# A change to a kernel

A Trainium2 kernel in Tile for eight cores. Each change is traced through the code before it is run; then its result is given, and at the end why.

## The inputs

From the reference program:

~~~python
kernel_name = 'mk_flamingo_gated_d1_seqx_r2_d42bd2'
~~~

The reference program's inputs, by name, type and shape, before any split over the cores:

~~~text
x: bfloat16 [8, 224, 512]
ctx_1024: bfloat16 [8, 750, 512]
g_xattn: bfloat16 [1]
g_ffn: bfloat16 [1]
L0_xattn_Wq: bfloat16 [512, 512]
L0_xattn_Wkv: bfloat16 [512, 1024]
L0_xattn_Wout: bfloat16 [512, 512]
L0_xattn_gm: bfloat16 [512]
L0_xattn_bm: bfloat16 [512]
L0_xattn_gl: bfloat16 [512]
L0_xattn_bl: bfloat16 [512]
L0_ffn_W_fc: bfloat16 [2048, 512]
L0_ffn_W_proj: bfloat16 [512, 2048]
~~~

## The kernel

This version passes the check below. Lines that stand in the diff are not repeated here, as marked.

~~~python
# ... lines 1 to 5 stand in the diff
ALU = mybir.AluOpType
ACTF = mybir.ActivationFunctionType
# ... lines 8 to 18 stand in the diff
    core = ("core_a", "core_b", "hbm")
# ... lines 20 to 27 stand in the diff
    def count(y):
        mem, n = f(0.0), 0
        for _ in range(5):
            reset = f(1.0) if mem - f(1.0) > 0 else f(0.0)
            mem = f(f(f(0.9) * mem) + y) - reset * f(1.0)
            n += int(mem - f(1.0) > 0)
        return n
    out = []
    for k in range(5):
        lo, hi = f(0.0), f(4.0)
        while True:
            mid = f((np.float64(lo) + np.float64(hi)) / 2)
            if mid == lo or mid == hi:
                break
            if count(mid) <= k:
                lo = mid
            else:
# ... lines 45 to 277 stand in the diff
~~~

## The check

Each version is built for the chip and then run in the instruction-level simulator with its race detector on. The run must end, and the outputs must be finite and agree with the reference within bounds. A version can fail by a data race, a semaphore race, a deadlock, NaN or inf, wrong values, a read of memory that it has not written, or a refusal by the build. The simulator fills memory that was never written with NaN and refuses most reads of bytes that still belong to an earlier tile. Tile gives a tile its slot at its first write; tiles of one tag take their slots in the order in which the code first writes them, while other ready work may be reordered; a deadlock over slots is found when the kernel is built.

## Change 1, to the kernel above

~~~diff
--- before.py
+++ after.py
@@ -1,5 +1,6 @@
 import numpy as np
 from concourse import mybir
+from concourse.libnrt import PhysicalAddress, get_dma_mask_from_physical, logical_to_physical_core_id
 F32 = mybir.dt.float32
 F16 = mybir.dt.float16
 BF16 = mybir.dt.bfloat16
@@ -8,11 +9,10 @@
 AX = mybir.AxisListType
 B, NQ, NC, D = 8, 224, 750, 512
 NK = NC + NQ
-NKP = 976
-KH = 487
-JT, JW = 8, 122
+JT = 8
+LASTK = NK - 7 * 128
 H, DH = 8, 64
-IT, IW = 2, 112
+QO, QW = (0, 128), (128, 96)
 FF = 2048
 EPS = 1e-5
 def input_shard_spec():
@@ -20,8 +20,6 @@
     return {
         "x": (core, None, None),
         "ctx_1024": (core, None, None),
-        "L0_ffn_W_fc": (core, None),
-        "L0_ffn_W_proj": (None, core),
     }
 def _spike_thresholds():
     f = np.float32
@@ -45,233 +43,414 @@
                 hi = mid
         out.append(float(lo))
     return out
+ORDER = """
+    warm st0 gm st1 r0 sx r1 cn0 st23 tc01 tc00 ec03 cn1 rx ec01 ec02:D tc11 ec00:D tc10 ec13:D ec12 v0
+    st45 r23 ec11 ec10 v1 lat r45 gl cn2 tl0 ev1 cn3 tl1 el1:D tc21 wf3 el0 cn4 tc20 cn5 el3 el2:D tc31
+    ec23 ec22:D tc30 ec21:D ec33 ec20:D ka1 ec31 ec32:D wf2 ec30:D kb1 kc1 q0 ek1:D wp2 q1 eq0:D s11
+    eq1:D wp1 ka0 mx110 kb0 kc0 mx111 ex110 wf0 ex111 s10 mx100 ek0 ka2 wp3 kb2 mx101 ex100 kc2 ex101 s00
+    wf1 mx000 ek2 ka3 kb3 mx001 ex000 kc3 tp10 ex001 s21 mx210 ek3 tp11 s01 mx211 ex210 wp0 mx010 ex211
+    v2 mx011 ex010 v3 tp21 ex011 s31 mx310 ev3 v4 tp01 mx311 ex310 v5 tp00 ex311 s20 ev5 mx200 v6 tp31
+    mx201 ex200 v7 evx s30 ev7:D ex201 mx300 tp20 pv21 mx301 pv01 ex300 pv31 ex301 pv11 no11 pv00 no01
+    tp30 pv10 pot1 eo1:D no00 wo1 pv20 x11 sf1 pv30 rf1 no10 pot0 xn1 eo0:D xt1 wo0 et1:D fc01 x10 fc11
+    sf0 re01 fc21 sq01 rf0 re11 sq11 fc31 re21 xn0 py00 sq21 re31 xt0 py01 sq31 et0 py02 py03 fc20 lg0
+    fc00 re20 sq20 py13 re00 fc10 lg1 py23 re10 sq00 fc30 lg2 pa0 re30 py33 sq30 sq10 pa1 lg3 pa2 pa3 pb0
+    lfa pb1 pb2 pb3 lfb
+"""
 def kernel(tc, ins, outs):
     nc = tc.nc
     x_d = ins["x"][0]
     ctx_d = ins["ctx_1024"][0]
     out_d = outs[0]
     thr = _spike_thresholds()
+    ET = mybir.EngineType
+    V, S, G, T = nc.vector, nc.scalar, nc.gpsimd, nc.tensor
     import contextlib
     with contextlib.ExitStack() as st:
         cp = st.enter_context(tc.sbuf_pool(name="const", bufs=1))
         wk = st.enter_context(tc.sbuf_pool(name="work", bufs=1))
-        ps = st.enter_context(tc.psum_pool(name="ps", bufs=2))
-        xin = cp.tile([IW, IT, D], BF16, name="xin")
-        for t in range(IT):
-            nc.sync.dma_start(out=xin[:, t, :], in_=x_d[t * IW:(t + 1) * IW, :])
+        ps = st.enter_context(tc.psum_pool(name="ps", bufs=1))
+        def psum(shape, dt, name):
+            return ps.tile(shape, dt, name=name, tag="U", bufs=4)
+        xin = cp.tile([128, 2, D], BF16, name="xin")
         cin = cp.tile([128, 6, D], BF16, name="cin")
-        for t in range(6):
-            r = min(128, NC - t * 128)
-            nc.sync.dma_start(out=cin[:r, t, :], in_=ctx_d[t * 128:t * 128 + r, :])
         gb = cp.tile([128, 4, 4], BF16, name="gb")
-        for i, k in enumerate(["gm", "bm", "gl", "bl"]):
+        gates = cp.tile([128, 2], BF16, name="gates")
+        wq = cp.tile([128, 4, D], BF16, name="wq")
+        wk_ = cp.tile([128, 4, D], BF16, name="wk_")
+        wv = cp.tile([128, 4, D], BF16, name="wv")
+        wout = cp.tile([128, 4, D], BF16, name="wout")
+        wfcT = cp.tile([128, 4, FF], BF16, name="wfcT")
+        wpjT = cp.tile([128, FF // 128, D], BF16, name="wpjT")
+        kv_r = ins["L0_xattn_Wkv"].rearrange("(c p) e -> p c e", p=128)
+        def load_vec(i, k):
             nc.scalar.dma_start(out=gb[:, i, :], in_=ins["L0_xattn_" + k].rearrange("(c p) -> p c", p=128))
-        gates = cp.tile([128, 2], BF16, name="gates")
-        nc.scalar.dma_start(out=gates[:, 0:1], in_=ins["g_xattn"].rearrange("(a b) -> a b", a=1).broadcast_to((128, 1)))
-        nc.scalar.dma_start(out=gates[:, 1:2], in_=ins["g_ffn"].rearrange("(a b) -> a b", a=1).broadcast_to((128, 1)))
-        wq = cp.tile([128, 4, D], BF16, name="wq")
-        nc.scalar.dma_start(out=wq[:], in_=ins["L0_xattn_Wq"].rearrange("(c p) e -> p c e", p=128))
-        wfc = cp.tile([128, 2, D], BF16, name="wfc")
-        nc.scalar.dma_start(out=wfc[:], in_=ins["L0_ffn_W_fc"].rearrange("(t p) d -> p t d", p=128))
-        wpj = cp.tile([128, 4, 256], BF16, name="wpj")
-        nc.scalar.dma_start(out=wpj[:], in_=ins["L0_ffn_W_proj"].rearrange("(c p) f -> p c f", p=128))
-        wkv = cp.tile([128, 4, 2 * D], BF16, name="wkv")
-        nc.scalar.dma_start(out=wkv[:], in_=ins["L0_xattn_Wkv"].rearrange("(c p) e -> p c e", p=128))
-        wout = cp.tile([128, 4, D], BF16, name="wout")
-        nc.scalar.dma_start(out=wout[:], in_=ins["L0_xattn_Wout"].rearrange("(c p) e -> p c e", p=128))
+        nc.sync.dma_start(out=cin[:, 0, :], in_=ctx_d[0:128, :])
+        load_vec(0, "gm")
+        nc.sync.dma_start(out=cin[:, 1, :], in_=ctx_d[128:256, :])
+        load_vec(1, "bm")
+        nc.sync.dma_start(out=xin[:, 0, :], in_=x_d[0:128, :])
+        nc.sync.dma_start(out=xin[:96, 1, :], in_=x_d[128:224, :])
+        nc.sync.dma_start(out=cin[:, 2:4, :], in_=ctx_d[256:512, :].rearrange("(t p) d -> p t d", p=128))
+        nc.sync.dma_start(out=wv[:], in_=kv_r[:, :, D:2 * D])
+        nc.sync.dma_start(out=cin[:, 4, :], in_=ctx_d[512:640, :])
+        nc.sync.dma_start(out=cin[:110, 5, :], in_=ctx_d[640:750, :])
+        nc.sync.dma_start(out=wk_[:], in_=kv_r[:, :, 0:D])
+        nc.sync.dma_start(out=wq[:], in_=ins["L0_xattn_Wq"].rearrange("(c p) e -> p c e", p=128))
+        nc.sync.dma_start(out=gates[:, 0:1], in_=ins["g_xattn"].rearrange("(a b) -> a b", a=1).broadcast_to((128, 1)))
+        nc.sync.dma_start(out=gates[:, 1:2], in_=ins["g_ffn"].rearrange("(a b) -> a b", a=1).broadcast_to((128, 1)))
+        nc.sync.dma_start(out=wout[:], in_=ins["L0_xattn_Wout"].rearrange("(c p) e -> p c e", p=128))
         ident = cp.tile([128, 128], F16, name="ident")
-        nc.gpsimd.memset(ident[:], 1.0)
-        nc.gpsimd.affine_select(out=ident[:], in_=ident[:], compare_op=ALU.is_equal, fill=0.0, base=0,
-                                pattern=[[-1, 128]], channel_multiplier=1)
-        identb = cp.tile([128, 128], BF16, name="identb")
-        nc.gpsimd.tensor_copy(identb[:], ident[:])
-        sel = cp.tile([8, 8, DH], F16, name="sel")
-        nc.gpsimd.memset(sel[:], 1.0)
-        nc.gpsimd.affine_select(out=sel[:], in_=sel[:], compare_op=ALU.is_equal, fill=0.0, base=0,
-                                pattern=[[-1, 8], [0, DH]], channel_multiplier=1)
-        mhalf = cp.tile([128, 8], F32, name="mhalf")
-        nc.gpsimd.memset(mhalf[:], -0.5)
-        gbf = cp.tile([128, 4, 4], F32, name="gbf")
-        nc.gpsimd.tensor_copy(gbf[:], gb[:])
+        G.memset(ident[:], 1.0)
+        G.affine_select(out=ident[:], in_=ident[:], compare_op=ALU.is_equal, fill=0.0, base=0,
+                        pattern=[[-1, 128]], channel_multiplier=1)
+        mhalf = cp.tile([128, 2], F32, name="mhalf")
+        G.memset(mhalf[:], -0.5)
+        mv = {}
+        for n, w in (("0", 1), ("1", 1), ("23", 2), ("45", 2)):
+            mv[n] = wk.tile([128, w, 2], F32, name="mv" + n)
+            G.memset(mv[n][:], 1.0)
+        xs = wk.tile([128, 2, 2], F32, name="xs")
+        G.memset(xs[:], float(D))
+        mvf = [wk.tile([128, 2], F32, name=f"mvf{it}") for it in range(2)]
+        G.memset(mvf[1][:], 1.0)
+        kT = cp.tile([128, 4, NK], F16, name="kT")
+        v = cp.tile([128, JT, H, DH + 1], F16, name="v")
+        G.memset(v[:, :, :, DH:DH + 1], 1.0)
+        pexp = [cp.tile([128, 2, 1024], F16, name=f"pexp{i}") for i in range(4)]
+        for t_ in pexp:
+            G.memset(t_[:, :, NK:1024], 0.0)
+        pT = [[cp.tile([128, 2 * JT * QW[it] + 128 - QW[it]], F16, name=f"pT{it}_{p_}") for p_ in range(4)]
+              for it in range(2)]
+        for p_ in range(4):
+            G.memset(pT[1][p_][:, 2 * 768:2 * 768 + 32], 0.0)
+        negm = [cp.tile([128, H], F32, name=f"negm{it}") for it in range(2)]
+        gbt = cp.tile([128, 4, 4], F32, name="gbt")
+        lat = wk.tile([128, 2, D], F16, name="lat")
+        junk = wk.tile([128, D], BF16, name="junk")
+        lnT = cp.tile([128, 4, NK], F16, name="lnT")
+        cn = wk.tile([128, 6, D], F16, name="cn")
+        qT = cp.tile([128, 4, NQ], F16, name="qT")
         tg = cp.tile([128, 2], F32, name="tg")
-        nc.scalar.activation(tg[:], gates[:], ACTF.Tanh)
         tg5 = cp.tile([128, 1], F32, name="tg5")
-        nc.gpsimd.tensor_scalar(tg5[:], tg[:, 1:2], 0.2, None, ALU.mult)
-        wmine = cp.tile([128, 2048], BF16, name="wmine")
-        pw = ps.tile([128, 4, 256], BF16, name="pw", tag="mm")
-        for c in range(4):
+        o16 = [cp.tile([128, H, DH], F16, name=f"o16_{it}") for it in range(2)]
+        oT = [wk.tile([128, 4, QW[it]], F16, name=f"oT{it}") for it in range(2)]
+        x1 = [cp.tile([128, D], F32, name=f"x1_{it}") for it in range(2)]
+        xn = [cp.tile([128, D], F16, name=f"xn{it}") for it in range(2)]
+        xnT = [cp.tile([128, 4, QW[it]], F16, name=f"xnT{it}") for it in range(2)]
+        hT = [cp.tile([128, 16, QW[it]], BF16, name=f"hT{it}") for it in range(2)]
+        xout = [cp.tile([128, D], BF16, name=f"xout{it}") for it in range(2)]
+        rs_ = {}
+        pt = {}
+        CT = {0: ("0", 0), 1: ("1", 0), 2: ("23", 0), 3: ("23", 1), 4: ("45", 0), 5: ("45", 1)}
+        GR = [[0], [1], [2, 3], [4, 5]]
+        def rows(k):
+            return min(128, NC - k * 128)
+        def copy(dve, dst, src):
+            if dve:
+                V.tensor_copy(dst, src)
+            else:
+                S.activation(dst, src, ACTF.Copy)
+        def affine(dve, dst, src, i, c):
+            if dve:
+                V.tensor_scalar(dst, src, gbt[:, i, c:c + 1], gbt[:, i + 1, c:c + 1], ALU.mult, ALU.add)
+            else:
+                S.activation(dst, src, ACTF.Identity, scale=gbt[:, i, c:c + 1], bias=gbt[:, i + 1, c:c + 1])
+        def warm(n):
+            p = psum([128, 512], F32, "pwarm")
+            for _ in range(n):
+                T.matmul(p[:, 0:128], lhsT=ident[:], rhs=ident[:], start=True, stop=True)
+        def stats(*jobs):
+            s6 = []
+            for m, src, r in jobs:
+                s6.append(wk.tile([128, 6], F32, name=f"s6_{len(names)}"))
+                names.append(0)
+                V.bn_stats(s6[-1][:r], src)
+            for (m, src, r), s_ in zip(jobs, s6):
+                V.bn_aggr(m, s_[:r])
+        names = []
+        def rstd(name, var, w):
+            r = wk.tile([128, w], F32, name="r" + name)
+            G.tensor_scalar(r[:], var, 1.0, EPS, ALU.mult, ALU.add)
+            G.tensor_tensor(r[:], r[:], mhalf[:, 0:w], ALU.pow)
+            rs_[name] = r
+        def st_(a, dve):
+            stats(*[(mv[a][:rows(k), CT[k][1], :], cin[:rows(k), k, :], rows(k)) for k in map(int, a)])
+        def sx(a, dve):
             for t in range(2):
-                nc.tensor.transpose(pw[:, c, t * 128:(t + 1) * 128], wfc[:, t, c * 128:(c + 1) * 128], identb[:])
-        nc.vector.tensor_copy(wmine[:, 0:1024], pw[:].rearrange("p a b -> p (a b)"))
-        pw2 = ps.tile([128, 2, 512], BF16, name="pw2", tag="mm")
-        for t in range(2):
+                w = QW[t]
+                S.activation(junk[:w], xin[:w, t, :], ACTF.Copy, accum_out=xs[:w, 0, t:t + 1])
+                S.activation(junk[:w], xin[:w, t, :], ACTF.Square, accum_out=xs[:w, 1, t:t + 1])
+        def rx(a, dve):
+            nm = wk.tile([128, 2], F32, name="nmx")
+            m2 = wk.tile([128, 2], F32, name="m2x")
+            r = wk.tile([128, 2], F32, name="rx")
+            G.tensor_scalar(nm[:], xs[:, 0, :], -1.0 / D, 0.0, ALU.mult, ALU.add)
+            G.tensor_scalar(r[:], xs[:, 1, :], (1.0 + EPS) / D, EPS * EPS, ALU.mult, ALU.add)
+            G.tensor_scalar(m2[:], nm[:], 1.0 + EPS, 0.0, ALU.mult, ALU.add)
+            G.tensor_tensor(m2[:], m2[:], nm[:], ALU.mult)
+            G.tensor_tensor(r[:], r[:], m2[:], ALU.subtract)
+            G.tensor_tensor(r[:], r[:], mhalf[:], ALU.pow)
+            rs_["x"], rs_["nmx"] = r, nm
+        def r_(a, dve):
+            if a[0] == "f":
+                rstd(a, mvf[int(a[1])][:, 1:2], 1)
+            else:
+                rstd(a, mv[a][:, :, 1], len(a))
+        def lat_(a, dve):
+            for t in range(2):
+                V.tensor_scalar(lat[:QW[t], t, :], xin[:QW[t], t, :], rs_["nmx"][:QW[t], t:t + 1], rs_["x"][:QW[t], t:t + 1],
+                                ALU.add, ALU.mult)
+        def cn_(a, dve):
+            k = int(a)
+            m, t = CT[k]
+            rr = rows(k)
+            V.tensor_scalar(cn[:rr, k, :], cin[:rr, k, :], mv[m][:rr, t, 0:1], rs_[m][:rr, t:t + 1], ALU.subtract, ALU.mult)
+        def gm(a, dve):
+            V.tensor_copy(gbt[:, 0:2, :], gb[:, 0:2, :])
+        def gl(a, dve):
+            V.tensor_copy(gbt[:, 2:4, :], gb[:, 2:4, :])
+        def tl(a, dve):
+            p = pt["tl" + a] = psum([128, 2, NQ], F16, "plt")
+            for cc in range(2):
+                c = 2 * int(a) + cc
+                for t in range(2):
+                    T.transpose(p[:, cc, QO[t]:QO[t] + QW[t]], lat[:QW[t], t, c * 128:(c + 1) * 128], ident[:QW[t], :QW[t]])
+        def el(a, dve):
+            c = int(a)
+            affine(dve, lnT[:, c, NC:NK], pt[f"tl{c // 2}"][:, c % 2, :], 2, c)
+        def tc_(a, dve):
+            g, c2 = int(a[0]), int(a[1])
+            p = pt["tc" + a] = psum([128, 2, 256], F16, "pct")
+            for cc in range(2):
+                c, n = 2 * c2 + cc, 0
+                for k in GR[g]:
+                    rr = rows(k)
+                    T.transpose(p[:, cc, n:n + rr], cn[:rr, k, c * 128:(c + 1) * 128], ident[:rr, :rr])
+                    n += rr
+        def ec(a, dve):
+            g, c = int(a[0]), int(a[1])
+            n, o = sum(rows(k) for k in GR[g]), GR[g][0] * 128
+            affine(dve, lnT[:, c, o:o + n], pt[f"tc{g}{c // 2}"][:, c % 2, :n], 0, c)
+        def q_(a, dve):
+            p = pt["q" + a] = psum([128, 2, 512], F32, "pq")
+            for mm_ in range(2):
+                m = int(a) * 2 + mm_
+                for c in range(4):
+                    T.matmul(p[:, mm_, 0:NQ], lhsT=wq[:, c, m * 128:(m + 1) * 128], rhs=lnT[:, c, NC:NK],
+                             start=(c == 0), stop=(c == 3))
+        def eq(a, dve):
+            m = 2 * int(a)
+            if dve:
+                V.tensor_scalar(qT[:, m:m + 2, :], pt["q" + a][:, :, 0:NQ], 8.0, None, ALU.mult)
+            else:
+                S.activation(qT[:, m:m + 2, :], pt["q" + a][:, :, 0:NQ], ACTF.Copy, scale=8.0)
+        def k_(part, m, dve):
+            if part == 0:
+                pt[f"k{m}"] = psum([128, 1024], F32, "pk")
+            a, b = ((0, 256), (256, 512), (512, NK))[part]
             for c in range(4):
-                nc.tensor.transpose(pw2[:, t, c * 128:(c + 1) * 128], wpj[:, c, t * 128:(t + 1) * 128], identb[:])
-        nc.vector.tensor_copy(wmine[:, 1024:2048], pw2[:].rearrange("p a b -> p (a b)"))
-        wall = cp.tile([128, 8, 2048], BF16, name="wall")
-        with tc.collective(replica_groups=[list(range(8))], shared_outs=[wall[:]], sems=1) as cc:
-            (recv,) = cc.sems
-            inc = cc.remote_dma_broadcast_einops(wall[:], wmine[:], remote_sem=recv, repeat="R p f -> S p R f")
-            cc.wait_inc(recv, inc, acquire=[wall[:]])
-        lnT = cp.tile([128, 4, NKP], F16, name="lnT")
-        nc.gpsimd.memset(lnT[:, :, NK:NKP], 0.0)
-        def stats(src, rows, name):
-            s6 = wk.tile([128, 6], F32, name="s6" + name)
-            nc.vector.bn_stats(s6[:rows], src)
-            mv = wk.tile([128, 2], F32, name="mv" + name)
-            nc.vector.bn_aggr(mv[:rows], s6[:rows])
-            return mv
-        def rstd(mv, rows, a, b, name):
-            r = wk.tile([128, 1], F32, name="r" + name)
-            nc.gpsimd.tensor_scalar(r[:rows], mv[:rows, 1:2], a, b, ALU.mult, ALU.add)
-            nc.gpsimd.tensor_tensor(r[:rows], r[:rows], mhalf[:rows, 0:1], ALU.pow)
-            return r
-        lat = wk.tile([128, IT, D], F16, name="lat")
-        for t in range(IT):
-            mv = stats(xin[:, t, :], IW, f"x{t}")
-            r = rstd(mv, IW, 1.0 + EPS, EPS * EPS, f"x{t}")
-            nc.vector.tensor_scalar(lat[:IW, t, :], xin[:, t, :], mv[:IW, 0:1], r[:IW], ALU.subtract, ALU.mult)
-        for c in range(4):
-            p = ps.tile([128, NQ], F16, name="plt", tag="mm")
-            for t in range(IT):
-                nc.tensor.transpose(p[:, t * IW:(t + 1) * IW], lat[:IW, t, c * 128:(c + 1) * 128], ident[:IW, :IW])
-            nc.vector.tensor_scalar(lnT[:, c, NC:NK], p[:], gbf[:, 2, c:c + 1], gbf[:, 3, c:c + 1], ALU.mult, ALU.add)
-        qT = cp.tile([128, 4, NQ], F16, name="qT")
-        for m2 in range(2):
-            p = ps.tile([128, 2, NQ], F32, name="pq", tag="mm")
-            for mm in range(2):
-                m = m2 * 2 + mm
+                T.matmul(pt[f"k{m}"][:, a:b], lhsT=wk_[:, c, m * 128:(m + 1) * 128], rhs=lnT[:, c, a:b],
+                         start=(c == 0), stop=(c == 3))
+        def ek(a, dve):
+            copy(dve, kT[:, int(a), :], pt["k" + a][:, 0:NK])
+        def v_(a, dve):
+            j = int(a)
+            if j % 2 == 0:
+                pt[f"v{j // 2}"] = psum([128, 2, 512], F32, "pv")
+            kw = 128 if j < 7 else LASTK
+            for c in range(4):
+                T.matmul(pt[f"v{j // 2}"][:kw, j % 2, :], lhsT=lnT[:, c, j * 128:j * 128 + kw], rhs=wv[:, c, :],
+                         start=(c == 0), stop=(c == 3))
+        def ev(a, dve):
+            p = pt["v3" if a == "x" else f"v{int(a) // 2}"]
+            if a in "x7":
+                j = 6 if a == "x" else 7
+                kw = 128 if j < 7 else LASTK
+                copy(dve, v[:kw, j, :, 0:DH], p[:kw, j - 6, :].rearrange("p (h d) -> p h d", h=H))
+            else:
+                j = int(a) - 1
+                copy(dve, v[:, j:j + 2, :, 0:DH], p[:].rearrange("p j (h d) -> p j h d", h=H))
+        unit = []
+        def s_(a, dve):
+            pr, it = int(a[0]), int(a[1])
+            w = QW[it]
+            pt["pe" + a] = pexp[len(unit) % 4]
+            unit.append(a)
+            s = [psum([128, 1024], F32, "s") for _ in range(2)]
+            for lo, hi in ((0, 512), (512, NK)):
+                for hh in range(2):
+                    hb = hh * DH
+                    T.matmul(s[hh][:w, lo:hi], lhsT=qT[hb:hb + DH, pr, QO[it]:QO[it] + w],
+                             rhs=kT[hb:hb + DH, pr, lo:hi], start=True, stop=True)
+            pt["s" + a] = s
+        def mx(a, dve):
+            pr, it, hh = map(int, a)
+            w, h = QW[it], 2 * pr + hh
+            V.tensor_reduce(negm[it][:w, h:h + 1], pt["s" + a[:2]][hh][:w, 0:NK], axis=AX.X, op=ALU.max, negate=True)
+        def ex(a, dve):
+            pr, it, hh = map(int, a)
+            w, h = QW[it], 2 * pr + hh
+            S.activation(pt["pe" + a[:2]][:w, hh, 0:NK], pt["s" + a[:2]][hh][:w, 0:NK], ACTF.Exp, bias=negm[it][:w, h:h + 1])
+        def tp(a, dve):
+            pr, it = int(a[0]), int(a[1])
+            w = QW[it]
+            nc.sync.dma_start_transpose(out=pT[it][pr][:, 0:2 * JT * w].rearrange("p (j q) -> p j q", j=2 * JT),
+                                        in_=pt["pe" + a][:w].rearrange("p a b -> p (a b)"))
+        def wf(a, dve):
+            i = int(a)
+            nc.sync.dma_start_transpose(out=wfcT[:, :, i * 512:(i + 1) * 512], in_=ins["L0_ffn_W_fc"][i * 512:(i + 1) * 512, :])
+        def wp(a, dve):
+            i = int(a)
+            nc.sync.dma_start_transpose(out=wpjT[:, 4 * i:4 * i + 4, :], in_=ins["L0_ffn_W_proj"][:, i * 512:(i + 1) * 512])
+        def pv(a, dve):
+            pr, it = int(a[0]), int(a[1])
+            w = QW[it]
+            if pr % 2 == 0:
+                pt[f"o{pr // 2}{it}"] = psum([128, 4, DH + 1], F32, "po")
+            po = pt[f"o{pr // 2}{it}"]
+            for hh in range(2):
+                for j in range(JT):
+                    kw = 128 if j < 7 else LASTK
+                    T.matmul(po[:, pr % 2 * 2 + hh, :], lhsT=pT[it][pr][:kw, (hh * JT + j) * w:(hh * JT + j) * w + 128],
+                             rhs=v[:kw, j, 2 * pr + hh, :], start=(j == 0), stop=(j == JT - 1))
+        def no(a, dve):
+            g, it = int(a[0]), int(a[1])
+            w, po = QW[it], pt["o" + a]
+            rs = wk.tile([128, 4], F32, name=f"rs{a}")
+            V.reciprocal(rs[:w], po[:w, :, DH])
+            V.tensor_tensor(o16[it][:w, 4 * g:4 * g + 4, :], po[:w, :, 0:DH],
+                            rs[:w].unsqueeze(2).broadcast_to((w, 4, DH)), ALU.mult)
+        def pot(a, dve):
+            it = int(a)
+            w = QW[it]
+            p = pt["pot" + a] = psum([128, 4, w], F16, "pot")
+            for c in range(4):
+                T.transpose(p[:, c, :], o16[it][:w, 2 * c:2 * c + 2, :].rearrange("p a b -> p (a b)"), ident[:w, :w])
+        def eo(a, dve):
+            copy(dve, oT[int(a)][:], pt["pot" + a][:])
+        def wo(a, dve):
+            it = int(a)
+            p = pt["wo" + a] = psum([128, D], F32, "pa")
+            for c in range(4):
+                T.matmul(p[:QW[it]], lhsT=oT[it][:, c, :], rhs=wout[:, c, :], start=(c == 0), stop=(c == 3))
+        def x1_(a, dve):
+            it = int(a)
+            w = QW[it]
+            V.scalar_tensor_tensor(x1[it][:w], pt["wo" + a][:w], tg[:w, 0:1], xin[:w, it, :], ALU.mult, ALU.add)
+        def sf(a, dve):
+            it = int(a)
+            stats((mvf[it][:QW[it]], x1[it][:QW[it]], QW[it]))
+        def xn_(a, dve):
+            it = int(a)
+            w = QW[it]
+            V.tensor_scalar(xn[it][:w], x1[it][:w], mvf[it][:w, 0:1], rs_["f" + a][:w], ALU.subtract, ALU.mult)
+        def xt(a, dve):
+            it = int(a)
+            w = QW[it]
+            p = pt["xt" + a] = psum([128, 4, w], F16, "pxt")
+            for c in range(4):
+                T.transpose(p[:, c, :], xn[it][:w, c * 128:(c + 1) * 128], ident[:w, :w])
+        def et(a, dve):
+            copy(dve, xnT[int(a)][:], pt["xt" + a][:])
+        def fc(a, dve):
+            q, it = int(a[0]), int(a[1])
+            p = pt["fc" + a] = psum([128, 4, 128], F32, "pf")
+            for k in range(4):
+                f = q * 4 + k
                 for c in range(4):
-                    nc.tensor.matmul(p[:, mm, :], lhsT=wq[:, c, m * 128:(m + 1) * 128], rhs=lnT[:, c, NC:NK],
-                                     start=(c == 0), stop=(c == 3))
-            nc.scalar.activation(qT[:, m2 * 2:m2 * 2 + 2, :], p[:], ACTF.Copy, scale=8.0)
-        cn = wk.tile([128, 6, D], F16, name="cn")
-        for t in range(6):
-            rr = min(128, NC - t * 128)
-            mv = stats(cin[:rr, t, :], rr, f"c{t}")
-            r = rstd(mv, rr, 1.0, EPS, f"c{t}")
-            nc.vector.tensor_scalar(cn[:rr, t, :], cin[:rr, t, :], mv[:rr, 0:1], r[:rr], ALU.subtract, ALU.mult)
-        for g in range(2):
-            for c in range(4):
-                p = ps.tile([128, 384], F16, name="pct", tag="mm")
-                n = 0
-                for t in range(3 * g, 3 * g + 3):
-                    rr = min(128, NC - t * 128)
-                    nc.tensor.transpose(p[:, n:n + rr], cn[:rr, t, c * 128:(c + 1) * 128], ident[:rr, :rr])
-                    n += rr
-                dst = lnT[:, c, g * 384:g * 384 + n]
-                if c % 2:
-                    nc.scalar.activation(dst, p[:, :n], ACTF.Identity, scale=gbf[:, 0, c:c + 1], bias=gbf[:, 1, c:c + 1])
+                    T.matmul(p[:, k, :QW[it]], lhsT=wfcT[:, c, f * 128:(f + 1) * 128], rhs=xnT[it][:, c, :],
+                             start=(c == 0), stop=(c == 3))
+        def re_(a, dve):
+            it = int(a[1])
+            rl = pt["rl" + a] = wk.tile([128, 4, QW[it]], F16, name="rl" + a)
+            S.activation(rl[:], pt["fc" + a][:, :, :QW[it]], ACTF.Relu)
+        def sq(a, dve):
+            q, it = int(a[0]), int(a[1])
+            V.tensor_tensor(hT[it][:, q * 4:q * 4 + 4, :], pt["rl" + a][:], pt["rl" + a][:], ALU.mult)
+        def proj(key, it, lo, hi, q):
+            if q == 0:
+                pt[key] = psum([128, hi - lo], F32, "py")
+            for f in range(4 * q, 4 * q + 4):
+                T.matmul(pt[key][:QW[it]], lhsT=hT[it][:, f, :], rhs=wpjT[:, f, lo:hi], start=(f == 0), stop=(f == 15))
+        def lif(key, it, lo, hi, parts):
+            w, py, n = QW[it], pt[key], (hi - lo) // parts
+            acc = wk.tile([128, hi - lo], F32, name=f"acc{it}{lo}")
+            sl = [slice(i * n, (i + 1) * n) for i in range(parts)]
+            for s in sl:
+                V.tensor_scalar(acc[:w, s], py[:w, s], thr[0], None, ALU.is_gt)
+            for k in range(1, 5):
+                for s in sl:
+                    V.scalar_tensor_tensor(acc[:w, s], py[:w, s], thr[k], acc[:w, s], ALU.is_gt, ALU.add)
+            for s in sl:
+                V.scalar_tensor_tensor(xout[it][:w, lo:hi][:, s], acc[:w, s], tg5[:w], x1[it][:w, lo:hi][:, s], ALU.mult, ALU.add)
+        def pab(half, a):
+            proj("p" + half, 0, 256 * (half == "b"), 256 + 256 * (half == "b"), int(a))
+        def lf(a, dve):
+            lif("p" + a, 0, 256 * (a == "b"), 256 + 256 * (a == "b"), 1)
+        def py_(a, dve):
+            i = int(a[0])
+            for q in ([int(a[1])] if i == 0 else range(4)):
+                proj(f"py{i}", 1, 128 * i, 128 * i + 128, q)
+        def lg(a, dve):
+            i = int(a)
+            lif(f"py{i}", 1, 128 * i, 128 * i + 128, 2)
+        def warm_(a, dve):
+            warm(36)
+            wtab = wk.tile([128, 1], F32, name="wtab")
+            S.activation(wtab[:], mhalf[:, 0:1], ACTF.Exp)
+            load_vec(2, "gl")
+            load_vec(3, "bl")
+        def gate():
+            S.activation(tg[:], gates[:], ACTF.Tanh)
+            G.tensor_scalar(tg5[:], tg[:, 1:2], 0.2, None, ALU.mult)
+        STAGES = dict(warm=warm_, sx=sx, rx=rx, lat=lat_, gm=gm, gl=gl, st=st_, r=r_, cn=cn_, tl=tl, el=el, tc=tc_, ec=ec,
+                      q=q_, eq=eq, ka=lambda a, d: k_(0, int(a), d), kb=lambda a, d: k_(1, int(a), d),
+                      kc=lambda a, d: k_(2, int(a), d), ek=ek, v=v_, ev=ev, s=s_, mx=mx, ex=ex, tp=tp, wf=wf, wp=wp, pv=pv,
+                      no=no, pot=pot, eo=eo, wo=wo, x=x1_, sf=sf, rf=lambda a, d: r_("f" + a, d), xn=xn_, xt=xt, et=et, fc=fc,
+                      re=re_, sq=sq, pa=lambda a, d: pab("a", a), pb=lambda a, d: pab("b", a), lf=lf, py=py_, lg=lg)
+        with tc.manual_schedule(engines={ET.PE, ET.DVE, ET.Activation, ET.Pool, ET.SP}):
+            for op in ORDER.split():
+                op, _, eng = op.partition(":")
+                if op in STAGES:
+                    STAGES[op]("", eng == "D")
+                elif op == "evx":
+                    ev("x", eng == "D")
+                elif op in ("lfa", "lfb"):
+                    lf(op[2], False)
+                elif op[:2] == "x1":
+                    x1_(op[2:], False)
                 else:
-                    nc.vector.tensor_scalar(dst, p[:, :n], gbf[:, 0, c:c + 1], gbf[:, 1, c:c + 1], ALU.mult, ALU.add)
-        kT = cp.tile([128, 4, NKP], F16, name="kT")
-        v = cp.tile([128, JT, D], F16, name="v")
-        def kproj(m):
-            p = ps.tile([128, 2, 512], F32, name="pk", tag="S")
-            for c in range(4):
-                for h in range(2):
-                    nc.tensor.matmul(p[:, h, 0:488], lhsT=wkv[:, c, m * 128:(m + 1) * 128],
-                                     rhs=lnT[:, c, h * 488:(h + 1) * 488], start=(c == 0), stop=(c == 3))
-            nc.scalar.activation(kT[:, m, :].rearrange("p (a b) -> p a b", a=2), p[:, :, 0:488], ACTF.Copy)
-        def vproj(j):
-            p = ps.tile([128, D], F32, name="pv", tag="mm")
-            for c in range(4):
-                nc.tensor.matmul(p[:JW, :], lhsT=lnT[:, c, j * JW:(j + 1) * JW], rhs=wkv[:, c, D:2 * D],
-                                 start=(c == 0), stop=(c == 3))
-            if j % 2:
-                nc.vector.tensor_copy(v[:JW, j, :], p[:JW, :])
-            else:
-                nc.scalar.activation(v[:JW, j, :], p[:JW, :], ACTF.Copy)
-        for m in range(4):
-            kproj(m)
-        for j in range(JT):
-            vproj(j)
-        pexp = [wk.tile([128, NKP], F16, name=f"pexp{i}") for i in range(4)]
-        for t_ in pexp:
-            nc.gpsimd.memset(t_[:, NK:NKP], 0.0)
-        xT_out = cp.tile([IW, IT, D], BF16, name="xout")
-        for it in range(IT):
-            negm = wk.tile([128, H], F32, name=f"negm{it}")
-            ssum = wk.tile([128, H], F32, name=f"ssum{it}")
-            po = ps.tile([128, 4, IW], F32, name="po", tag="po", bufs=1)
-            pts = []
-            for h in range(H):
-                pr, hb = h // 2, (h % 2) * DH
-                s = ps.tile([128, 2, 512], F32, name="s", tag="S")
-                for hf in range(2):
-                    nc.tensor.matmul(s[:IW, hf, 0:KH], lhsT=qT[hb:hb + DH, pr, it * IW:(it + 1) * IW],
-                                     rhs=kT[hb:hb + DH, pr, hf * KH:(hf + 1) * KH], start=True, stop=True)
-                nc.vector.tensor_reduce(negm[:IW, h:h + 1], s[:IW, :, 0:KH], axis=AX.XY, op=ALU.max, negate=True)
-                pe = pexp[h % 4]
-                nc.scalar.activation(pe[:IW, 0:NK].rearrange("p (a b) -> p a b", a=2), s[:IW, :, 0:KH], ACTF.Exp,
-                                     bias=negm[:IW, h:h + 1], accum_out=ssum[:IW, h:h + 1])
-                pt = ps.tile([128, JT, IW], F16, name="pt", tag="mm")
-                for j in range(JT):
-                    nc.tensor.transpose(pt[:JW, j, :], pe[:IW, j * JW:(j + 1) * JW], ident[:IW, :IW])
-                pts_ = wk.tile([128, JT, IW], F16, name="pts", tag="pts", bufs=3)
-                nc.vector.tensor_copy(pts_[:JW], pt[:JW])
-                pts.append(pts_)
-                if h % 2:
-                    for j in range(JT):
-                        for hh in range(2):
-                            hd = h - 1 + hh
-                            nc.tensor.matmul(po[hh * DH:(hh + 1) * DH, pr, :], lhsT=v[:JW, j, hd * DH:(hd + 1) * DH],
-                                             rhs=pts[hd][:JW, j, :], start=(j == 0), stop=(j == JT - 1))
-            rs = wk.tile([128, H], F32, name=f"rs{it}")
-            nc.vector.reciprocal(rs[:IW], ssum[:IW])
-            rs16 = wk.tile([128, H], F16, name=f"rs16{it}")
-            nc.vector.tensor_copy(rs16[:IW], rs[:IW])
-            prt = ps.tile([8, IW], F16, name="prt", tag="mm")
-            nc.tensor.transpose(prt[:, :], rs16[:IW, :], ident[:IW, :IW])
-            rsT = wk.tile([8, IW], F16, name=f"rsT{it}")
-            nc.vector.tensor_copy(rsT[:], prt[:])
-            pb = ps.tile([128, 4, IW], F32, name="pb", tag="mm")
-            for pr in range(4):
-                nc.tensor.matmul(pb[:, pr, :], lhsT=sel[:, 2 * pr:2 * pr + 2, :].rearrange("p a b -> p (a b)"),
-                                 rhs=rsT[:], start=True, stop=True)
-            bc = wk.tile([128, 4, IW], F32, name=f"bc{it}")
-            nc.scalar.activation(bc[:], pb[:], ACTF.Copy)
-            oT = wk.tile([128, 4, IW], F16, name=f"oT{it}")
-            nc.vector.tensor_tensor(oT[:], po[:], bc[:], ALU.mult)
-            pa = ps.tile([128, D], F32, name="pa", tag="mm")
-            for c in range(4):
-                nc.tensor.matmul(pa[:IW], lhsT=oT[:, c, :], rhs=wout[:, c, :], start=(c == 0), stop=(c == 3))
-            x1 = wk.tile([128, D], F32, name=f"x1{it}")
-            nc.vector.scalar_tensor_tensor(x1[:IW], pa[:IW], tg[:IW, 0:1], xin[:, it, :], ALU.mult, ALU.add)
-            mv = stats(x1[:IW], IW, f"f{it}")
-            r = rstd(mv, IW, 1.0, EPS, f"f{it}")
-            xn = wk.tile([128, D], F16, name=f"xn{it}")
-            nc.vector.tensor_scalar(xn[:IW], x1[:IW], mv[:IW, 0:1], r[:IW], ALU.subtract, ALU.mult)
-            pxt = ps.tile([128, 4, IW], F16, name="pxt", tag="mm")
-            for c in range(4):
-                nc.tensor.transpose(pxt[:, c, :], xn[:IW, c * 128:(c + 1) * 128], ident[:IW, :IW])
-            xnT = wk.tile([128, 4, IW], F16, name=f"xnT{it}")
-            nc.vector.tensor_copy(xnT[:], pxt[:])
-            hT = wk.tile([128, 16, IW], BF16, name=f"hT{it}")
-            for q4 in range(4):
-                pf = ps.tile([128, 4, IW], F32, name="pf", tag="mm")
-                for k in range(4):
-                    f = q4 * 4 + k
-                    rk, t = f // 2, f % 2
-                    for c in range(4):
-                        nc.tensor.matmul(pf[:, k, :], lhsT=wall[:, rk, c * 256 + t * 128:c * 256 + (t + 1) * 128],
-                                         rhs=xnT[:, c, :], start=(c == 0), stop=(c == 3))
-                rl = wk.tile([128, 4, IW], F16, name="rl", tag="rl", bufs=2)
-                nc.scalar.activation(rl[:], pf[:], ACTF.Relu)
-                nc.vector.tensor_tensor(hT[:, q4 * 4:q4 * 4 + 4, :], rl[:], rl[:], ALU.mult)
-            py = ps.tile([128, D], F32, name="py", tag="mm")
-            for f in range(16):
-                rk, t = f // 2, f % 2
-                nc.tensor.matmul(py[:IW], lhsT=hT[:, f, :], rhs=wall[:, rk, 1024 + t * 512:1024 + (t + 1) * 512],
-                                 start=(f == 0), stop=(f == 15))
-            acc = wk.tile([128, D], F32, name=f"acc{it}")
-            nc.vector.tensor_scalar(acc[:IW], py[:IW], thr[0], None, ALU.is_gt)
-            for k in range(1, 5):
-                nc.vector.scalar_tensor_tensor(acc[:IW], py[:IW], thr[k], acc[:IW], ALU.is_gt, ALU.add)
-            nc.vector.scalar_tensor_tensor(xT_out[:, it, :], acc[:IW], tg5[:IW], x1[:IW], ALU.mult, ALU.add)
-            oall = cp.tile([IW, 8, D], BF16, name=f"oall{it}")
-            with tc.collective(replica_groups=[list(range(8))], shared_outs=[oall[:]], sems=1) as cc:
-                (recv,) = cc.sems
-                inc = cc.remote_dma_broadcast_einops(oall[:], xT_out[:, it, :], remote_sem=recv, repeat="R p f -> S p R f")
-                cc.wait_inc(recv, inc, acquire=[oall[:]])
-            nc.sync.dma_start(out=out_d[:, it * IW:(it + 1) * IW, :].rearrange("r p f -> p r f"), in_=oall[:])
+                    name = op.rstrip("0123456789")
+                    STAGES[name](op[len(name):], eng == "D")
+                if op == "ek1":
+                    gate()
+                if op in ("tc00", "tc11"):
+                    warm(4)
+        chunks = [(0, 0, 512), (1, 0, 256), (1, 256, 512)]
+        land = [cp.tile([128, 7, b - a], BF16, name=f"land{i}") for i, (_, a, b) in enumerate(chunks)]
+        def route(arm):
+            rank = arm.logical % 8
+            root = logical_to_physical_core_id(arm.logical - rank, arm.node_id_4 & 1, trn_type="TRN2")
+            phys = [logical_to_physical_core_id(arm.logical - rank + r, arm.node_id_4 & 1, trn_type="TRN2")
+                    for r in range(8)]
+            masks = [get_dma_mask_from_physical(p_, root) for p_ in phys]
+            return rank, PhysicalAddress.from_phys(root, node_id=arm.node_id_4), masks
+        def outputs():
+            for it, a, b in chunks:
+                nc.scalar.dma_start(out=out_d[0, QO[it]:QO[it] + QW[it], a:b], in_=xout[it][:QW[it], a:b])
+            with tc.collective(replica_groups=[list(range(8))], shared_outs=[t_[:] for t_ in land], sems=3) as cc:
+                for arm in tc.SwitchCoreId([ET.Pool, ET.SP]):
+                    rank, root, masks = route(arm)
+                    if not rank:
+                        cc.wait_entry_barrier(synchronizes=[t_[:] for t_ in land])
+                    for i, (it, a, b) in enumerate(chunks):
+                        w, o = QW[it], QO[it]
+                        if rank:
+                            cc.remote_dma(land[i][:w, rank - 1, :], xout[it][:w, a:b], remote_sem=cc.sems[i],
+                                          pid=root.pnc, routing_id=root.rid, dma_engine_mask=masks[rank])
+                        else:
+                            cc.wait_inc(cc.sems[i], sum(bin(m).count("1") for m in masks[1:]),
+                                        acquire=[land[i][:w]])
+                            nc.sync.dma_start(out=out_d[1:8, o:o + w, a:b].rearrange("r p f -> p r f"),
+                                              in_=land[i][:w])
+        outputs()
~~~

### Trace

1. The diff, hunk by hunk.
- Imports: three routing helpers.
- Constants: `LASTK = 974 - 896 = 78`, `QO, QW = (0, 128), (128, 96)`.
- Shard spec: `L0_ffn_W_fc` and `L0_ffn_W_proj` are now whole on every core.
- `ORDER` with `tc.manual_schedule` replaces automatic ordering on five engines.
- PSUM: one tag `U` with 4 slots, the largest tile `[128, 1024]` F32.
- The weight gather is gone, replaced by transposing loads into `wfcT` and `wpjT`.
- Probabilities are transposed by DMA from `pexp` into `pT`; row sums come from a ones column in `v`.
- Latent statistics are sums taken on ScalarE into `xs`.
- The output goes to rank 0 by `remote_dma` into `land`, with three semaphores.

2. PSUM space. The largest tile is 4096 bytes, two banks, so 4 slots fill 8 banks exactly. In `k`, columns 0:256 and 256:512 share a bank, and `ka` stops before `kb` starts. The Trainium skill's PSUM page says that `first_mm` clears bits, not data, so the finished half survives. 512:974 is 462 columns in the second bank. `po` takes 260 words, with one group completed before the next. All fit.

3. Can the fixed order deadlock over the four slots? First trips: `warm` is unread. `tc01`, `tc00` and the extra `pwarm` make three. `ec03` and `ec02` free `tc01` before `tc11`; `ec01` and `ec00` free `tc00` before `tc10`. `v0` joins `tc10`, which `ec11` and `ec10` free. Next `tl1`, `tc21`, `tc20` make three, and `tc20`, `tc31`, `tc30` three. `k1` replaces the freed `tc21`/`tc20`.

4. Middle: `s11` takes two beside `q1`, and `eq1` follows. `s01` takes two beside the two of `s21`, after `ek3` has freed `k3`: four. `v2` follows `ex211`, so it has a slot.

5. The tightest place is `mx201 ex200 v7 evx s30 ev7:D ex201`. Is that five tiles? `s20[0]` was finished by `mx200` and `ex200`. What remains is `v3`, waiting for `ev7`, and `s20[1]`, waiting for `ex201`. The two of `s30` make four. Then `pv21` and `pv01` join `s30`'s two: four again. `pv00` comes after `no11`. From there to `pb3` at most three are live. No cycle is found.

6. Order of data. `v0` reads `lnT[:, c, 0:128]` after `ec00` to `ec03`. `v1` follows `ec10` to `ec13`. `kc1` follows `ec30`, and the `el` stages precede it. `s11` needs `eq0` and `ek1`, both earlier. `py02` follows `sq21`; `py03` follows `sq31`; `pa1` follows `sq10`. Names parse: `x11` goes to `x1_("1")`, `evx` and `lfa` have their own arms, and `py13` runs all four `q`.

7. `pexp` rotation over `s11 s10 s00 s21 s01 s31 s20 s30`. `s01` reuses slot 0, and `tp11` stands before `ex010`. `s31` follows `tp10`, `ex200` follows `tp00`, `ex300` follows `tp21`. Each read precedes the overwrite in code, and Tile waits on it. Columns 974:1024 are zeroed once and never overwritten.

8. Bounds in `pv`. For `it = 1` the last start is `15*96 = 1440`, and plus 128 it is 1568, the tile's width `1536 + 32`. The last 32 columns are memset at 1536:1568. The extra 32 stationary columns only make output rows 96 to 127, which `no` skips through `[:w]`. For `j = 7` only 78 partitions are read, in both `pT` and `v`. Closed.

9. Transposing loads. `W_fc[i*512:, :]` gives `[128, 4, 512]`, indexed (d within c, c, f), which is how `fc` uses it. `W_proj[:, i*512:]` gives f on partitions, four groups, d last; `proj` reads it so. Types are two bytes, and 96, 128 and 512 rows are multiples of 16. All are issued from `nc.sync`, so there is one transpose stream; the skill's corruption needs two.

10. `s` uses K = 64 at partitions 0 and 64, two row tiles. The two heads write separate tiles, hence separate banks, so they cannot collide.

11. Unwritten rows. `mv` and `mvf[1]` are memset to 1.0, so variance 1 is harmless. `xs` is memset to 512.0. For rows 96:128 of `t = 1`: `nm = -1`; `r` is fl(1.00001) plus 1e-10, and the addend is below half an ulp of fp32; `m2` is fl(1.00001). The difference is 0, and `pow` with -0.5 gives inf in `rx[96:, 1]`. Does it spread? `lat_` reads `[:QW[t]]`, 96 rows, so nothing consumes it. Only a check of finiteness on every intermediate would object; the stated rule names the outputs.

12. SBUF. Weights take about 48 KiB, `pexp` and `pT` about 44 KiB, `kT`, `v` and `lnT` about 23 KiB, `land` 14 KiB; with the rest the total is near 181 KiB, well under 208. GpSimd touches no PSUM; `no` and `x1_` each take one PSUM tensor operand.

13. The collective. `land[i]` has seven columns, rank - 1 selects one, and each is written by one sender. Each chunk has its own semaphore, and `wait_inc` asks for the popcount of all seven masks, so no partial count satisfies it. The final load out follows `acquire=[land[i][:w]]`. `land` comes from a `bufs=1` pool and reuses no earlier bytes. Rank 0 names the entry barrier; how a sender's `remote_dma` waits for it lies in the builder and is not printed. The transposes on a sender precede its `xout` by data.

14. Output ownership. Only rank 0 fills `out_d[1:8]`; others write only `out_d[0]`. The printed lines do not show that other cores' copies are compared, so this stays a doubt.

15. Weighing. No fault is certain from the printed lines. The residual risks are the unused inf of step 11 and the ownership of step 14. The riskiest new access is `s30`'s pair of slots, closed by `ex200` standing before it. The forecast is a pass.

Verdict before the run: it passes the check (chance of passing: 69 in 100).

### Result

The version passed the check.

## Why change 1 passed

A near version read memory that it had not written, or went out of bounds:

~~~text
concourse.bass_interp.WorkerFailure: Worker process crashed during simulation: 1 (exit code 1), 2 (exit code 1), 3 (exit code 1), 4 (exit code 1), 5 (exit code 1), 6 (exit code 1), 7 (exit code 1), 8 (exit code 1)
Worker 1 raised RuntimeError: Attempt to read data for sbuf tensor gb_105 (id: 8) accessed memory that's uninitialized
(The other workers' errors are in this exception's `raised`, and on stderr.)
~~~

From that version to this one:

~~~diff
--- before.py
+++ after.py
@@ -399,4 +399,6 @@
             wtab = wk.tile([128, 1], F32, name="wtab")
             S.activation(wtab[:], mhalf[:, 0:1], ACTF.Exp)
+            load_vec(2, "gl")
+            load_vec(3, "bl")
         def gate():
             S.activation(tg[:], gates[:], ACTF.Tanh)
~~~

The place nearest to failure is the second half of `gb`. The change replaces the loop over `["gm", "bm", "gl", "bl"]` with separate loads: `load_vec(0, "gm")` and `load_vec(1, "bm")` stand with the first DMAs, while rows 2 and 3 are loaded only inside `warm_`, by `load_vec(2, "gl")` and `load_vec(3, "bl")`. `gm` reads `gb[:, 0:2, :]`, which the early pair writes. `gl` reads `gb[:, 2:4, :]` in `V.tensor_copy(gbt[:, 2:4, :], gb[:, 2:4, :])`.

`warm` is the first word of `ORDER` and `gl` comes much later, between `r45` and `cn2`, so the write stands before the read in code, and Tile makes the copy wait for those DMAs. The near version differs only by lacking the two loads, and its message names `gb_105` as uninitialized. The message does not name the instruction; the copy in `gl` is the only printed read of rows 2 and 3, so it is the likely one.

The deciding rule comes from the check's statement and the message: the simulator refuses a read such as this copy's of SBUF bytes never written. The old kernel was protected by its loop, which loaded all four vectors.

The other risks hold as printed: at most four `U` slots are live, each `pexp` slot is transposed before reuse, and each `land` chunk has its own semaphore.

On a chip. No chip run of this version is shown, and a pass in the simulator leaves that open.

The trace in hindsight. The outcome was reached through steps 3 to 5, the slot count, and steps 6 to 8 and 13; recounted, they hold, and so does the 181 KiB of step 12. None examines `gb`, though its loads were split and two moved into `warm_`, so the place where the near version broke went unchecked; step 6 traces `lnT` but not the affine constants behind it. The pass settles two doubts for this check: the inf of step 11 in rows 96 to 127 did not count, and the ownership of `out_d[1:8]` in step 14 was accepted. Step 13 left the senders' side of the entry barrier to unprinted builder lines.

To carry over. When a change splits one loading loop into separate loads placed in different functions, list every slice of the tile and find the load that writes it, and check that this load stands before the first read in the new order.
